# A change to a kernel

A Trainium2 kernel in raw Bass. Each change is traced through the code before it is run; then its result is given, and at the end why.

## The inputs

From the reference program:

~~~python
kernel_name = 'mk_gps_d1_gnn_r16_01db31'
~~~

The reference program's inputs, by name, type and shape:

~~~text
x: float32 [3125, 256]
src: int32 [53125]
dst: int32 [53125]
edge_weight: float32 [53125]
L0_gnn_W: float32 [256, 256]
L0_gnn_b: float32 [256]
L0_mix_Wq: float32 [256, 256]
L0_mix_Wk: float32 [256, 256]
L0_mix_Wv: float32 [256, 256]
L0_mix_Wm: float32 [256, 256]
L0_mix_W1: float32 [512, 512]
L0_mix_W2: float32 [512, 256]
L0_mix_g1: float32 [256]
L0_mix_b1: float32 [256]
L0_mix_g2: float32 [256]
L0_mix_b2: float32 [256]
L0_ffn_gate_w: float32 [256, 16]
L0_ffn_gate_b: float32 [16]
L0_ffn_w1: float32 [16, 256, 512]
L0_ffn_w2: float32 [16, 256, 512]
L0_ffn_w3: float32 [16, 512, 256]
~~~

## The kernel

This version passes the check below. Parts that the changes do not touch are left out, as marked.

~~~python
from contextlib import ExitStack
import concourse.bass as bass
from concourse import mybir
ALU = mybir.AluOpType
ACT = mybir.ActivationFunctionType
F32 = mybir.dt.float32
BF16 = mybir.dt.bfloat16
I32 = mybir.dt.int32
AX = mybir.AxisListType.X
DVE = (mybir.EngineType.DVE,)
PE = (mybir.EngineType.PE,)
SP = (mybir.EngineType.SP,)
P = 128
U = 5
# ... lines 15 to 17 left out
def gps_layer(nc, x, src, dst, edge_weight, gnn_W, gnn_b, Wq, Wk, Wv, Wm, W1, W2, g1, b1, g2, b2,
              gate_w, gate_b, ew1, ew2, ew3, out):
    N, C = x.shape
    KC = C // P
    NT = -(-N // P)
    LAST = N - (NT - 1) * P
    TURNS = NT // U
    E = src.shape[0]
    GE = 25
    EP = N // GE
    NG = E // (EP * GE)
# ... lines 29 to 37 left out
    NE = gate_w.shape[1]
    EH = ew1.shape[2]
    EHC = EH // P
    ETILES = (2 * N + NE * (P - 1)) // P
# ... lines 42 to 53 stand in the diff
        def sem(name):
            return ctx.enter_context(nc.semaphore(name))
        xn = sb("xn", [P, NT, C])
        xnT = sb("xnT", [P, KC, NT * P])
# ... lines 58 to 61 left out
        iota = sb("iota", [P, P])
        iota1 = sb("iota1", [P, P])
        before = sb("before", [P, P])
        after = sb("after", [P, P])
# ... lines 66 to 80 left out
        values = sb("values", [P, U, KC, P + 1])
        KV = sb("KV", [P, KC, P + 1])
        KVd = sb("KVd", [P, KC, P + HPC])
        logits = sb("logits", [P, NT, NE])
        slots = sb("slots", [P, 2, NT], I32)
        slot_parts = sb("slot_parts", [P, 2, 2, NT], I32)
        token = sb("token", [P, NT, 2])
# ... lines 88 to 93 stand in the diff
        epsc = sb("epsc", [P, 1])
# ... lines 95 to 101 stand in the diff
        bin_f = sb("bin_f", [EP, NG * GE])
        piece = sb("piece", [EP, PIECES, NG * GE], BF16)
        in_bin = sb("in_bin", [EP, BINS, GE])
        count = sb("count", [EP, 1 + BINS * GE])
# ... lines 106 to 110 left out
        place_i = sb("place_i", [EP, 3, GE], I32)
# ... lines 112 to 116 left out
        pairs = [sb(f"pairs{h}", [1, 2, STEPS], I32) for h in range(2)]
        gather_i = [sb(f"gather_i{h}", [P, GT], I32) for h in range(2)]
# ... lines 119 to 121 left out
        hot = xn[:, :, :].rearrange("p t c -> p (t c)")[:, 0:STEPS * P].rearrange("p (k c) -> p k c", c=P)
        at = [NT * C]
        def ring(width, slots_=U, start=None):
            if start is not None:
                at[0] = start
            a = arena[:, at[0]:at[0] + slots_ * width].rearrange("p (s c) -> p s c", c=width)
            at[0] += slots_ * width
            return a
        tok = ring(C)
        feat = ring(C)
        neg = ring(C)
        wide = ring(2 * C)
        assert at[0] <= 2 * NT * C
        e_xT = ring(C, 2, 0)
        e_act = ring(EH, 2)
        e_hid = ring(EH, 2)
        e_y = ring(C, 2)
        e_space = xnT[:, :, :].rearrange("p k n -> p (k n)")
        slot_size = 2 * KC * EH + EHC * C
        e_slots = [arena[:, at[0] + s * slot_size:at[0] + (s + 1) * slot_size] for s in range(WS - 1)] + [e_space[:, 0:slot_size]]
        e_w1, e_w2, e_w3 = ([a[:, b:b + n] for a in e_slots]
                            for b, n in ((0, KC * EH), (KC * EH, KC * EH), (2 * KC * EH, EHC * C)))
        assert at[0] + (WS - 1) * slot_size <= 2 * NT * C
        e_x = e_space[:, slot_size:slot_size + WS * C].rearrange("p (s c) -> p s c", c=C)
# ... lines 146 to 151 stand in the diff
        n3 = ring(C)
# ... lines 153 to 161 stand in the diff
            for s in shape:
                n *= s
            a = arena[:, r_at[0]:r_at[0] + n]
            r_at[0] += n
# ... lines 166 to 169 left out
        bank = [psum[:, i * 512:(i + 1) * 512] for i in range(8)]
# ... lines 171 to 176 left out
        edges_loaded, weights_loaded, first_weights, zero_pad = sem("edges_loaded"), sem("weights_loaded"), sem("first_weights"), sem("zero_pad")
        consts_ready, var_ready, std_ready, xn_ready, xn_stored = sem("consts_ready"), sem("var_ready"), sem("std_ready"), sem("xn_ready"), sem("xn_stored")
        x_loaded = [sem(f"x_loaded{i}") for i in range(TURNS)]
        gnn_turned, gnnT_ready = sem("gnn_turned"), sem("gnnT_ready")
        ring_tok, ring_turned, ring_feat, ring_kept = sem("ring_tok"), sem("ring_turned"), sem("ring_feat"), sem("ring_kept")
        ring_kv, ring_v, ring_kexp, ring_k = sem("ring_kv"), sem("ring_v"), sem("ring_kexp"), sem("ring_k")
        kv_summed, kvd_ready = sem("kv_summed"), sem("kvd_ready")
        counts_ready, prefix_ready, record_ready, ordered_ready, list_ready = sem("counts_ready"), sem("prefix_ready"), sem("record_ready"), sem("ordered_ready"), sem("list_ready")
        hot_ready, met, flushed, group_added = sem("hot_ready"), sem("met"), sem("flushed"), sem("group_added")
        gathered = [[sem(f"gathered{h}_{q}") for q in range(GT // GC)] for h in range(2)]
        scaled, places_ready, slot_hot_ready = sem("scaled"), sem("places_ready"), sem("slot_hot_ready")
        x_back, x_base = sem("x_back"), sem("x_base")
        ring_q, ring_qneg, ring_qexp, ring_qelu = sem("ring_q"), sem("ring_qneg"), sem("ring_qexp"), sem("ring_qelu")
        ring_att, ring_msg, ring_msgT, ring_msgT_sb = sem("ring_att"), sem("ring_msg"), sem("ring_msgT"), sem("ring_msgT_sb")
        ring_mm, ring_n1, ring_n1T, ring_n1T_sb = sem("ring_mm"), sem("ring_n1"), sem("ring_n1T"), sem("ring_n1T_sb")
        ring_h, ring_h_sb, ring_h2, ring_h2_read = sem("ring_h"), sem("ring_h_sb"), sem("ring_h2"), sem("ring_h2_read")
        ring_nbr, ring_nbrT, ring_nbrT_sb, ring_gnn, ring_gnn_sb, ring_x1 = sem("ring_nbr"), sem("ring_nbrT"), sem("ring_nbrT_sb"), sem("ring_gnn"), sem("ring_gnn_sb"), sem("ring_x1")
        ring_n3, n3_stored, ring_n3T, ring_n3T_sb, ring_gate, logits_made = sem("ring_n3"), sem("n3_stored"), sem("ring_n3T"), sem("ring_n3T_sb"), sem("ring_gate"), sem("logits_made")
        ring_var = [sem(f"ring_var{n}") for n in range(3)]
        ring_std = [sem(f"ring_std{n}") for n in range(3)]
# ... lines 197 to 209 stand in the diff
            return t + 1
        def tile_of(a, i, j):
            return a[:].rearrange("p (a b) c -> p a b c", b=U)[:, bass.ds(i, 1), j, :].rearrange("p a c -> p (a c)")
        def xnT_of(k, i, j):
            return xnT[:, k, :].rearrange("p (a b c) -> p a b c", b=U, c=P)[:, bass.ds(i, 1), j, :].rearrange("p a c -> p (a c)")
        def edges_of(a, g):
            return a.rearrange("p (g c) -> p g c", c=GE)[:, bass.ds(g, 1), :].rearrange("p g c -> p (g c)")
# ... lines 217 to 221 left out
        def _(sp):
            sp.sem_inc(n3_stored, 16)
            for i in range(TURNS - 1):
                sp.dma_start(xn[:, i * U:(i + 1) * U, :], x_tiles[:, i * U:(i + 1) * U, :]).then_inc(x_loaded[i], 16)
            sp.dma_start(xn[:, NT - U:NT - 1, :], x_tiles[:, NT - U:NT - 1, :]).then_inc(x_loaded[TURNS - 1], 16)
            sp.wait_ge(zero_pad, 1)
            sp.dma_start(xn[0:LAST, NT - 1, :], x[(NT - 1) * P:N, :]).then_inc(x_loaded[TURNS - 1], 16)
            chunks = "(k p) n -> p k n"
            for a, b in ((gnn_raw[:, :, :], gnn_W), (wkv[:, :, 0:C], Wk), (wkv[:, :, C:2 * C], Wv)):
                sp.dma_start(a, b.rearrange(chunks, p=P)).then_inc(first_weights, 16)
            for a, b in ((src_i, src), (dst_i, dst), (wgt[:, :], edge_weight)):
                sp.dma_start(a, b.rearrange("(p c) -> p c", p=EP)).then_inc(edges_loaded, 16)
            loads = [(wq[:, :, :], Wq.rearrange(chunks, p=P)), (wm[:, :, :], Wm.rearrange(chunks, p=P)),
                     (w1[:, :, :], W1.rearrange(chunks, p=P)),
                     (w2[:, :, :], W2.rearrange(chunks, p=P)), (gw[:, :, :], gate_w.rearrange(chunks, p=P)),
                     (g2r[:, :], g2.rearrange("(a c) -> a c", a=1).to_broadcast([P, C])),
                     (bias_row[:, 0, :], b2.rearrange("(a c) -> a c", a=1).to_broadcast([P, C])),
                     (bias_row[:, 1, :], gnn_b.rearrange("(a c) -> a c", a=1).to_broadcast([P, C])),
                     (gate_row[:, :], gate_b.rearrange("(a c) -> a c", a=1).to_broadcast([P, NE]))]
            for a, b in loads:
                sp.dma_start(a, b).then_inc(weights_loaded, 16)
            with nc.allow_non_contiguous_dma(reason="two short columns"):
                for k in range(KC):
                    sp.dma_start(g1c[:, k:k + 1], g1[k * P:(k + 1) * P].rearrange("(p a) -> p a", a=1)).then_inc(weights_loaded, 16)
                    sp.dma_start(b1c[:, k:k + 1], b1[k * P:(k + 1) * P].rearrange("(p a) -> p a", a=1)).then_inc(weights_loaded, 16)
            sp.wait_ge(xn_ready, TURNS)
# ... lines 248 to 253 stand in the diff
                else:
# ... lines 255 to 261 stand in the diff
                for a, tiles, rest in ((x_again, x_tiles, x), (xn_again, xn_tiles, xn_rows)):
                    sp.dma_start(a[:, 0:U - 1, :], tiles[:, i * U:i * U + U - 1, :]).then_inc(x_back, 16)
                    if i < TURNS - 1:
                        sp.dma_start(a[:, U - 1, :], tiles[:, i * U + U - 1, :]).then_inc(x_back, 16)
                    else:
                        sp.dma_start(a[0:LAST, U - 1, :], rest[(NT - 1) * P:N, :]).then_inc(x_back, 16)
                if i >= 1:
                    store_n3(i - 1)
            store_n3(TURNS - 1)
            def e_owner(q, s):
                return nc.values_load(owner[0:1, :].rearrange("p (a b) -> p a b", b=WS)[:, bass.ds(q, 1), s], engines=SP,
                                   min_val=0, max_val=NE - 1,
                                   skip_runtime_bounds_check_because="it is a minimum with NE - 1 of a count")
            def e_load_weights(e, s, kinds):
                for w, b, k in kinds:
                    sp.dma_start(w[s].rearrange("p (k n) -> p k n", k=k),
                                 b.rearrange("e (k p) n -> e p k n", p=P)[bass.ds(e, 1), :, :, :].rearrange("e p k n -> (e p) k n"))\
                        .then_inc(e_weights[s], 16)
            up, down = ((e_w1, ew1, KC), (e_w2, ew2, KC)), ((e_w3, ew3, EHC),)
            sp.wait_ge(slots_ready, 1)
            sp.wait_ge(n3_stored, 16 + 16 * TURNS + 16)
# ... lines 283 to 288 stand in the diff
                    n = q * WS + s
                    e = e_owner(q, s)
                    sp.wait_ge(e_h2, n - WS + 3)
                    sp.nop(nofuse=True)
                    e_load_weights(e, s, up)
# ... lines 294 to 317 stand in the diff
                act.wait_ge(var_ready, i + 1)
                act.activation(x_root[:, 0, own], x_stat[:, own, 7], ACT.Sqrt, bias=epsc[:, 0:1]).then_inc(std_ready, 1)
            def slot_hot(g, part=0, parts=1):
                own = slice(part * GE // parts, (part + 1) * GE // parts)
# ... lines 322 to 324 left out
                for c in range(own.start, own.stop):
                    act.activation(in_slot[:, c, :], iota[0:EP, :], ACT.Abs, bias=place_f[:, 0, c:c + 1])
# ... lines 327 to 330 left out
            def kv_rows(i):
                act.wait_ge(xn_ready, i + 1)
                for j in range(U):
                    act.wait_ge(ring_turned, free(i * U + j))
                    act.activation(tok[:, j, :], xn[:, i * U + j, :], ACT.Copy).then_inc(ring_tok, 1)
            def kv_features(i):
                for j in range(U):
                    t = i * U + j
                    act.wait_ge(ring_turned, ready(t))
                    act.wait_ge(ring_kept, free(t))
                    act.activation(feat[:, j, :], bank[j][:, 0:C], ACT.Copy).then_inc(ring_feat, 1)
# ... lines 342 to 349 left out
            act.activation(gnnT[:, :, :], bank[5][:, :].rearrange("p (k n) -> p k n", k=KC), ACT.Copy).then_inc(gnnT_ready, 1)
            for i in range(TURNS):
                if i + 1 < TURNS:
                    kv_rows(i + 1)
                for j in range(U):
                    act.wait_ge(ring_kv, ready(i * U + j))
# ... lines 356 to 358 left out
                    act.activation(values[:, j, :, 0:P], bank[j][:, C:2 * C].rearrange("p (m c) -> p m c", m=KC), ACT.Copy).then_inc(ring_v, 1)
# ... lines 360 to 387 left out
            act.wait_ge(group_added, NG)
            def q_exp(i, j):
                act.wait_ge(ring_qneg, ready(i * U + j))
                act.nop(nofuse=True)
                act.activation(neg[:, j, :], neg[:, j, :], ACT.Exp).then_inc(ring_qexp, 1)
            def copy_out(i, j, produced, b, to, done):
                act.wait_ge(produced, ready(i * U + j))
                act.nop(nofuse=True)
                act.activation(to, bank[b][:, 0:C], ACT.Copy).then_inc(done, 1)
# ... lines 397 to 402 left out
            def std(n, i, j):
                act.wait_ge(ring_var[n], ready(i * U + j))
                act.nop(nofuse=True)
                act.activation(stat[:, n, j, 8:9], stat[:, n, j, 7:8], ACT.Sqrt, bias=epsc[:, 0:1]).then_inc(ring_std[n], 1)
            def n1_turned(i, j):
                act.wait_ge(ring_n1T, ready(i * U + j))
# ... lines 409 to 413 left out
            def hidden(i, j):
                act.wait_ge(ring_h, ready(i * U + j))
# ... lines 416 to 442 left out
            with act.Fori(1, TURNS) as i:
                dense(i, i - 1)
            for j in range(U + 1):
                if j < U:
                    std(2, TURNS - 1, j)
                if j >= 1:
                    n3_turned(TURNS - 1, j - 1)
            act.wait_ge(logits_neg, 1)
            act.activation(logits[:, :, :], logits[:, :, :], ACT.Exp).then_inc(exp_ready, 1)
            for c in range(2):
                act.wait_ge(etiles_made, c + 1)
                act.activation(numbered[:, c, :, 0, :], in_etile[:, c, :, :], ACT.Copy, scale=token[:, 0, 0:1]).then_inc(row_numbers, 1)
            act.preload_act_table(ACT.Silu)
            with act.Fori(0, ETILES // 2) as i:
                for h in range(2):
                    n = 2 * i + h
                    act.wait_ge(e_h1, n + 3)
# ... lines 460 to 480 stand in the diff
            pool.memset(ones[:, :], 1.0)
            pool.memset(zero[:, :], 0.0)
            pool.memset(ident[:, :], 0.0)
            pool.memset(before[:, :], 1.0)
            pool.memset(after[:, :], 1.0)
            pool.memset(valid[:, :], 1.0)
            pool.memset(values[:, :, :, :], 1.0)
# ... lines 488 to 491 left out
            pool.affine_select(out=ident[:, :], in_=ident[:, :], compare_op=ALU.not_equal, fill=1.0, base=0,
                               pattern=[[-1, P]], channel_multiplier=1)
            pool.affine_select(out=before[:, :], in_=before[:, :], compare_op=ALU.is_gt, fill=0.0, base=0,
                               pattern=[[1, P]], channel_multiplier=-1)
            pool.affine_select(out=after[:, :], in_=after[:, :], compare_op=ALU.is_gt, fill=0.0, base=0,
                               pattern=[[-1, P]], channel_multiplier=1)
            pool.affine_select(out=valid[:, NT - 1:NT], in_=valid[:, NT - 1:NT], compare_op=ALU.is_gt, fill=0.0, base=LAST,
                               pattern=[[0, 1]], channel_multiplier=-1)
# ... lines 500 to 506 stand in the diff
                pool.wait_ge(list_ready, g + 1)
                if not first:
                    pool.wait_ge(group_added, g - 1)
                pool.nop(nofuse=True)
                for t in range(GT):
                    pool.indirect_dma_start(rows[h][:, t, :], None, xn_rows,
                                            bass.IndirectOffsetOnAxis(ap=gather_i[h][:, t:t + 1], axis=0)).then_inc(gathered[h][t // GC], 16)
            def keep_features(i):
                for j in range(U):
                    pool.wait_ge(ring_feat, ready(i * U + j))
# ... lines 517 to 521 left out
            with pool.Fori(0, TURNS - 1) as i:
# ... lines 523 to 526 left out
            keep_features(TURNS - 1)
# ... lines 528 to 530 left out
            with pool.Fori(0, (NG - 3) // 2) as i:
# ... lines 532 to 537 left out
            def base(i):
# ... lines 539 to 542 left out
                for j in range(U):
                    pool.tensor_tensor(x_again[:, j, :], x_again[:, j, :], bias_row[:, 0, :], ALU.add)
                pool.drain()
                for j in range(U):
                    pool.tensor_tensor(x_again[:, j, :], x_again[:, j, :], xn_again[:, j, :], ALU.add)
                pool.drain()
                for j in range(U):
                    pool.wait_ge(ring_gnn_sb, ready(i * U + j))
                    pool.nop(nofuse=True)
                    pool.tensor_tensor(x_again[:, j, :], x_again[:, j, :], nbr[:, j, :], ALU.add).then_inc(x_base, 1)
                pool.drain()
            pool.wait_ge(group_added, NG)
            with pool.Fori(0, TURNS) as i:
                base(i)
            for c in range(2):
                pool.wait_ge(etiles_made, c + 1)
                pool.tensor_tensor(numbered[:, c, :, 1, :], in_etile[:, c, :, :],
                                   token[:, :, 1].unsqueeze(2).to_broadcast([P, NT, ETILES]), ALU.mult).then_inc(tile_numbers, 1)
            def e_gather(s):
                pool.indirect_dma_start(e_x[:, s, :], None, n3_rows, bass.IndirectOffsetOnAxis(ap=e_at[:, s:s + 1], axis=0))\
                    .then_inc(e_rows[s], 16)
            pool.wait_ge(tokens_ready, 1)
            pool.wait_ge(n3_stored, 16 + 16 * TURNS + 16)
            pool.tensor_copy(e_at[:, :], token_of[:, 0:WS])
# ... lines 567 to 578 stand in the diff
                    pool.nop(nofuse=True)
# ... lines 580 to 603 stand in the diff
                      ring_nbrT, ring_gnn, ring_n3T):
                pe.sem_inc(s, U)
            for s in (e_turned, e_h1, e_h2, e_out):
                pe.sem_inc(s, 2)
# ... lines 608 to 632 left out
            def kv_turn(i):
                for j in range(U):
                    pe.wait_ge(ring_tok, ready(i * U + j))
# ... lines 636 to 640 left out
            for i in range(TURNS):
# ... lines 642 to 648 left out
                for j in range(U):
                    pe.wait_ge(ring_feat, ready(i * U + j))
# ... lines 651 to 659 left out
                for j in range(U):
                    t = i * U + j
                    pe.wait_ge(ring_k, ready(t))
                    tokens = P if t < NT - 1 else LAST
# ... lines 664 to 705 left out
            pe.wait_ge(group_added, NG)
            def query(i, j):
                pe.wait_ge(ring_h2_read, free(i * U + j))
                pe.wait_ge(ring_kept, ready(i * U + j))
# ... lines 710 to 715 left out
            def turn_nbr(i, j):
                pe.wait_ge(ring_nbr, ready(i * U + j))
                pe.nop(nofuse=True)
                turn(j, nbr, 5 + j % 2).then_inc(ring_nbrT, 1)
            def project_nbr(i, j):
                pe.wait_ge(ring_nbrT_sb, ready(i * U + j))
# ... lines 722 to 727 left out
            def attend(i, j):
                pe.wait_ge(ring_qelu, ready(i * U + j))
# ... lines 730 to 734 left out
            def turn_msg(i, j):
                pe.wait_ge(ring_msg, ready(i * U + j))
                pe.nop(nofuse=True)
                turn(j, tok).then_inc(ring_msgT, 1)
            def merge(i, j):
                pe.wait_ge(ring_msgT_sb, ready(i * U + j))
                pe.nop(nofuse=True)
                project(j, wm, C).then_inc(ring_mm, 1)
            def turn_n1(i, j):
                pe.wait_ge(ring_n1, ready(i * U + j))
                pe.nop(nofuse=True)
                turn(j, tok).then_inc(ring_n1T, 1)
            def hidden(i, j):
                pe.wait_ge(ring_n1T_sb, ready(i * U + j))
# ... lines 749 to 755 left out
            def hidden_down(i, j):
                pe.wait_ge(ring_h_sb, ready(i * U + j))
# ... lines 758 to 762 left out
            def turn_n3(i, j):
                pe.wait_ge(ring_n3, ready(i * U + j))
                pe.nop(nofuse=True)
                turn(j, n3, 5 + j % 2).then_inc(ring_n3T, 1)
            def gate(i, j):
                pe.wait_ge(ring_n3T_sb, ready(i * U + j))
# ... lines 769 to 801 left out
            with pe.Fori(1, TURNS) as i:
                dense(i, i - 1)
            for step, j in ((turn_n3, 0), (turn_n3, 1), (gate, 0), (turn_n3, 2), (gate, 1), (turn_n3, 3), (gate, 2),
                            (turn_n3, 4), (gate, 3), (gate, 4)):
                step(TURNS - 1, j)
# ... lines 807 to 809 left out
            for c in range(2):
                for s in (places_made, row_numbers, tile_numbers):
                    pe.wait_ge(s, c + 1)
                for t in range(NT):
                    tokens = P if t < NT - 1 else LAST
                    last = pe.matmul(bank[6][:, 0:2 * ETILES], in_place[0:tokens, c, t, :],
# ... lines 816 to 821 stand in the diff
                pe.wait_ge(e_feat, n + 1)
                pe.nop(nofuse=True)
                for k in range(KC):
                    last = pe.transpose(bank[4 + h][:, k * P:(k + 1) * P], e_x[:, s, k * P:(k + 1) * P], ident[:, :])
# ... lines 826 to 838 left out
            def e_down(n, s):
                h = s % 2
                pe.wait_ge(e_hidden, n + 3)
                pe.wait_ge(e_out_sb, n + 1)
# ... lines 843 to 850 left out
            with pe.Fori(0, ETILES // WS - 1) as q:
                for s in range(WS):
                    e_up(q * WS + s + 1, q + (s + 1) // WS, (s + 1) % WS)
                    e_turn(q * WS + s + 2, q + (s + 2) // WS, (s + 2) % WS)
                    e_down(q * WS + s, s)
            q = ETILES // WS - 1
            for s in range(WS):
                if s + 1 < WS:
                    e_up(q * WS + s + 1, q, s + 1)
                if s + 2 < WS:
                    e_turn(q * WS + s + 2, q, s + 2)
                e_down(q * WS + s, s)
        @block.vector
        def _(dve):
# ... lines 865 to 871 stand in the diff
            for i in range(TURNS + 1):
                if i < TURNS:
                    dve.wait_ge(x_loaded[i], 16 if i < TURNS - 1 else 32)
                    for t in range(i * U, (i + 1) * U):
                        dve.bn_stats(x_stat[:, t, 0:6], xn[:, t, :])
# ... lines 877 to 880 left out
                if i >= 1:
# ... lines 882 to 885 left out
                    for t in range((i - 1) * U, i * U):
                        last = dve.tensor_scalar(xn[:, t, :], xn[:, t, :], x_stat[:, t, 6:7], x_root[:, 1, t:t + 1],
                                                 ALU.subtract, ALU.mult)
                    last.then_inc(xn_ready, 1)
            def count_bins(g):
                dve.tensor_tensor(in_bin[:, :, :], edges_of(bin_f[:, :], g).unsqueeze(1).to_broadcast([EP, BINS, GE]),
                                  iota[0:EP, 0:BINS].unsqueeze(2).to_broadcast([EP, BINS, GE]), ALU.is_equal)
                dve.drain()
                flat = in_bin[:, :, :].rearrange("p b c -> p (b c)")
                dve.tensor_tensor_scan(count[:, 1:1 + BINS * GE], flat, flat, 0.0, ALU.add, ALU.max).then_inc(counts_ready, 1)
            def find_places(g):
# ... lines 897 to 912 left out
                dve.tensor_scalar(place_f[:, 0, :], place_i[:, 2, :], -1.0, None, ALU.mult).then_inc(places_ready, 1)
# ... lines 914 to 943 left out
            def make_hot(h):
                for s in range(STEPS // SU):
                    own = slice(s * SU, (s + 1) * SU)
                    dve.tensor_tensor(hot[:, own, :], iota1[:, :].unsqueeze(1).to_broadcast([P, SU, P]),
                                      node[h][:, own].unsqueeze(2).to_broadcast([P, SU, P]), ALU.is_equal).then_inc(hot_ready, 1)
# ... lines 949 to 968 left out
            def keys(i):
                for j in range(U):
                    dve.wait_ge(ring_kexp, ready(i * U + j))
                    dve.scalar_tensor_tensor(wide[:, j, 0:C], bank[j][:, 0:C], 0.0, neg[:, j, :], ALU.max, ALU.add).then_inc(ring_k, 1)
# ... lines 973 to 999 left out
            dve.wait_ge(kv_summed, TURNS)
# ... lines 1001 to 1011 left out
            dve.wait_ge(ring_tok, ready(NT - 1))
# ... lines 1013 to 1019 left out
            def queries(i):
                for j in range(U + 2):
                    if j < U:
                        dve.wait_ge(ring_q, ready(i * U + j))
                        dve.nop(nofuse=True)
                        dve.tensor_scalar(neg[:, j, :], bank[j][:, 0:C], 0.0, None, ALU.min).then_inc(ring_qneg, 1)
                    if j >= 2:
                        t = j - 2
                        dve.wait_ge(ring_qexp, ready(i * U + t))
                        dve.nop(nofuse=True)
                        dve.scalar_tensor_tensor(wide[:, t, 0:C], bank[t][:, 0:C], 0.0, neg[:, t, :], ALU.max, ALU.add).then_inc(ring_qelu, 1)
            def messages(i):
                for j in range(U + 2):
# ... lines 1033 to 1046 left out
                    if j < U:
                        dve.wait_ge(ring_att, ready(i * U + j))
# ... lines 1049 to 1053 left out
            def layer_norm(n, i, produced, source, result):
                for j in range(U + 2):
                    if j < U:
                        if produced is not None:
                            dve.wait_ge(produced, ready(i * U + j))
                            dve.nop(nofuse=True)
                        dve.bn_stats(stat[:, n, j, 0:6], source(j))
                    if 1 <= j < U + 1:
                        dve.wait_ge(ring_std[n], ready(i * U + j - 1))
# ... lines 1063 to 1079 left out
            def residual(i):
                def result(j):
# ... lines 1082 to 1085 left out
                    if j >= 2:
# ... lines 1087 to 1089 left out
                        dve.scalar_tensor_tensor(tile_of(xn, i, t), tok[:, t, :], stat[:, 1, t, 9:10], x_again[:, t, :], ALU.mult, ALU.add)\
                            .then_inc(ring_x1, 1)
                return result
            def last_norm_and_gate(i):
# ... lines 1094 to 1097 left out
                x1 = lambda j: tile_of(xn, i, j)
# ... lines 1099 to 1101 left out
                dve.tensor_tensor(logits[:, :, :].rearrange("p (a b) e -> p a b e", b=U)[:, bass.ds(i, 1), :, :]
                                  .rearrange("p a b e -> p (a b) e"),
                                  bank[7][:, 0:U * NE].rearrange("p (b e) -> p b e", b=U),
                                  gate_row[:, :].unsqueeze(1).to_broadcast([P, U, NE]), ALU.add).then_inc(logits_made, 1)
# ... lines 1106 to 1128 left out
            dve.tensor_tensor(logits[:, :, :], logits[:, :, :], wide_of(top), ALU.subtract).then_inc(logits_neg, 1)
            dve.wait_ge(exp_ready, 1)
            dve.tensor_reduce(total, logits[:, :, :], AX, ALU.add)
# ... lines 1132 to 1134 left out
            dve.tensor_tensor(logits[:, :, :], logits[:, :, :], wide_of(total), ALU.mult)
            dve.drain()
            for c, chosen in ((0, hot1), (1, hot2)):
                dve.tensor_reduce(gates[:, c, :], logits[:, :, :], AX, ALU.max)
                dve.drain()
                dve.tensor_tensor(cand, logits[:, :, :], wide_of(gates[:, c, :]), ALU.not_equal)
                dve.drain()
                dve.scalar_tensor_tensor(cand, cand, float(NE), iota_e, ALU.mult, ALU.add)
# ... lines 1143 to 1147 left out
                if c == 0:
                    dve.scalar_tensor_tensor(logits[:, :, :], hot1, -2.0, logits[:, :, :], ALU.mult, ALU.add)
                    dve.drain()
            dve.tensor_tensor(total, gates[:, 0, :], gates[:, 1, :], ALU.add)
            dve.drain()
            dve.reciprocal(total, total)
# ... lines 1154 to 1159 stand in the diff
            dve.tensor_tensor(cand, hot1, hot2, ALU.add)
            dve.drain()
            dve.tensor_tensor(taken, cand.rearrange(by_expert), valid[:, :].unsqueeze(1).to_broadcast([P, NE, NT]), ALU.mult)
            dve.memset(run[:, 0:1], 0.0)
            dve.drain()
            flat = taken.rearrange("p e t -> p (e t)")
            dve.tensor_tensor_scan(run[:, 1:1 + NE * NT], flat, flat, 0.0, ALU.add, ALU.max)
# ... lines 1167 to 1169 left out
            dve.tensor_tensor(tiny[:, 0, 0:NE], end, begin, ALU.subtract).then_inc(choice_counts, 1)
            dve.wait_ge(choice_prefix, 1)
            tiles_i = routing(NE, dt=I32)
            dve.tensor_scalar(tiles_i, bank[7][:, 32:32 + NE], float(P - 1), None, ALU.add)
# ... lines 1174 to 1178 left out
            dve.tensor_tensor_scan(tiny[:, 2, 0:NE], tiny[:, 1, 0:NE], tiny[:, 1, 0:NE], 0.0, ALU.add, ALU.max)
            dve.drain()
            dve.tensor_tensor(tiny[:, 3, 0:NE], tiny[:, 2, 0:NE], tiny[:, 1, 0:NE], ALU.subtract)
            dve.drain()
            dve.scalar_tensor_tensor(tiny[:, 3, 0:NE], tiny[:, 3, 0:NE], float(P), begin, ALU.mult, ALU.subtract)
# ... lines 1184 to 1187 left out
            dve.tensor_tensor(spot, spot, tiny[:, 3, 0:NE].unsqueeze(2).to_broadcast([P, NE, NT]), ALU.add)
            dve.drain()
            for c, chosen in ((0, hot1), (1, hot2)):
                dve.tensor_tensor(taken, spot, chosen.rearrange(by_expert), ALU.mult)
                dve.drain()
                dve.tensor_reduce(first, taken.rearrange("p e t -> p t e"), AX, ALU.add)
                dve.drain()
                dve.tensor_copy(slots[:, c, :], first)
                dve.drain()
            over = routing(ETILES, NE)
            dve.tensor_tensor(over[0:1], tiny[0:1, 2, 0:NE].unsqueeze(1).to_broadcast([1, ETILES, NE]),
                              iota[0:1, 0:ETILES].unsqueeze(2).to_broadcast([1, ETILES, NE]), ALU.is_le)
            dve.drain()
            last_of = routing(ETILES)
            dve.tensor_reduce(last_of[0:1], over[0:1], AX, ALU.add)
            dve.drain()
            dve.tensor_scalar(last_of[0:1], last_of[0:1], float(NE - 1), None, ALU.min)
# ... lines 1205 to 1207 left out
            dve.tensor_scalar(slot_parts[:, 0, :, :], slots[:, :, :], P - 1, None, ALU.bitwise_and)
            dve.tensor_scalar(slot_parts[:, 1, :, :], slots[:, :, :], 7, None, ALU.arith_shift_right)
            dve.drain()
            for part, to, n, done in ((1, in_etile, ETILES, etiles_made), (0, in_place, P, places_made)):
# ... lines 1212 to 1224 stand in the diff
                dve.nop(nofuse=True)
                dve.tensor_copy(e_xT[:, h, :], bank[4 + h][:, 0:C]).then_inc(e_feat, 1)
            def e_gated(n, h):
                dve.wait_ge(e_silu, n + 3)
                dve.wait_ge(e_h2, n + 3)
                dve.wait_ge(e_out, n + 1)
                dve.nop(nofuse=True)
                dve.tensor_tensor(e_hid[:, h, :], bank[2 + h][:, :], e_act[:, h, :], ALU.mult).then_inc(e_hidden, 1)
# ... lines 1233 to 1241 stand in the diff
            for h in range(2):
                e_gated(h + 1, 1 - h)
                e_feature(h + 2, h)
                e_result(h, None, h)
            with dve.Fori(1, ETILES // 2 - 1) as i:
                for h in range(2):
                    e_gated(2 * i + h + 1, 1 - h)
                    e_feature(2 * i + h + 2, h)
                    e_result(2 * i + h, i, h)
# ... lines 1251 to 1272 stand in the diff
_OUTS = [((3125, 256), 'float32')]
def kernel(**inputs):
    import numpy as _np
    import concourse.bacc as _bacc
# ... lines 1277 to 1280 left out
    for name in _INS:
        a = _np.ascontiguousarray(inputs[name])
        arrays[f"in_{name}_dram"] = a
        args.append(nc.dram_tensor(f"in_{name}_dram", a.shape, _mybir.dt.from_np(a.dtype), kind="ExternalInput").ap())
    for i, (shape, dtype) in enumerate(_OUTS):
        dt = _mybir.dt.from_np(_np.dtype(dtype))
        args.append(nc.dram_tensor(f"out_{i}_dram", shape, dt, kind="ExternalOutput").ap())
# ... lines 1288 to 1290 left out
~~~

## The check

Each version is built for the chip and then run in the instruction-level simulator with its race detector on. The run must end, and the outputs must be finite and agree with the reference within bounds. A version can fail by a data race, a semaphore race, a deadlock, NaN or inf, wrong values, a read of memory that it has not written, or a refusal by the build. The simulator fills memory that was never written with NaN and refuses most reads of bytes that still belong to an earlier tile. The race detector takes semaphore waits and drains, with what follows from them, as order. Queue order serves between TensorE's matmuls and transposes, except in the row-tile case below; on another engine it does not order a compute instruction's write after an earlier compute instruction's read, whatever the distance. It also counts as data races, when nothing orders them, two engines on one PSUM bank and 32-partition quadrant, reads included; two matmuls from different row tiles of one tiling mode into one bank and quadrant; and two Pool instructions in which different Q7 cores both read or both write the same 16 partitions, the cores being counted from each operand's start partition. A wait on an engine's compute instruction covers its earlier compute instructions. Most reads of SBUF or PSUM bytes last written under another tensor's name are refused, padding included.

## Change 1, to the kernel above

~~~diff
--- before.py
+++ after.py
@@ -42,12 +42,11 @@
     HD = C // HEADS
     HPC = P // HD
     WS = 4
-    DT = 6
     assert NT == U * TURNS and EP * GE * NG == E and STEPS % SU == 0 and ETILES % WS == 0
-    assert NG % 2 == 1 and (NT - 1) % DT == 0
+    assert NG % 2 == 1
     xn_rows = nc.dram_tensor("xn_rows", [N, C], F32).ap()
     n3_rows = nc.dram_tensor("n3_rows", [N, C], F32).ap()
-    expert_rows = nc.dram_tensor("expert_rows", [ETILES * P, C], F32).ap()
+    sum_rows = nc.dram_tensor("sum_rows", [N + P, C], F32).ap()
     with ExitStack() as ctx:
         def sb(name, shape, dt=F32):
             return ctx.enter_context(nc.sbuf_tensor(name, shape, dt))
@@ -88,6 +87,8 @@
         token_tile = sb("token_tile", [P, ETILES])
         token_of = sb("token_of", [P, ETILES], I32)
         e_at = sb("e_at", [P, WS], I32)
+        back_to = sb("back_to", [P, 2], I32)
+        spare_row = sb("spare_row", [P, 1])
         gates = sb("gates", [P, 2, NT])
         owner = sb("owner", [1, ETILES], I32)
         tiny = sb("tiny", [P, 8, 32])
@@ -95,7 +96,6 @@
         x_stat = sb("x_stat", [P, NT, 8])
         x_root = sb("x_root", [P, 2, NT])
         stat = sb("stat", [P, 3, U, 10])
-        s_at = sb("s_at", [P, DT, 2], I32)
         edge_i = sb("edge_i", [EP, 3, NG * GE], I32)
         src_i, dst_i, part_i = edge_i[:, 0, :], edge_i[:, 1, :], edge_i[:, 2, :]
         wgt = sb("wgt", [EP, NG * GE])
@@ -146,6 +146,12 @@
         in_place = agg[:, :, :].rearrange("p t c -> p (t c)")[:, 0:NT * P].bitcast(BF16).rearrange("p (a t s) -> p a t s", a=2, s=P)
         in_etile = e_space[:, 0:NT * ETILES].bitcast(BF16).rearrange("p (a t n) -> p a t n", a=2, n=ETILES)
         numbered = e_space[:, NT * ETILES:3 * NT * ETILES].bitcast(BF16).rearrange("p (a t b n) -> p a t b n", a=2, b=2, n=ETILES)
+        spare = values[:, :, :, :].rearrange("p u k c -> p (u k c)")
+        back_at = spare[:, 0:ETILES].bitcast(I32)
+        unused, slot_gate = spare[:, ETILES:2 * ETILES], spare[:, 2 * ETILES:3 * ETILES]
+        gate_rest = spare[:, 3 * ETILES:3 * ETILES + 2 * NT].rearrange("p (a t) -> p a t", a=2)
+        gate_piece = spare[:, 3 * ETILES + 2 * NT:3 * ETILES + 5 * NT].bitcast(BF16).rearrange("p (a n t) -> p a n t", a=2, n=3)
+        gated = xn[:, :, :].rearrange("p t c -> p (t c)")[:, 0:3 * NT * ETILES].bitcast(BF16).rearrange("p (a t b n) -> p a t b n", a=2, b=3, n=ETILES)
         x_again = ring(C, U, 0)
         nbr = ring(C)
         xn_again = ring(C)
@@ -153,9 +159,6 @@
         nbrT = ring(C, 2)
         n3T = ring(C, 2)
         assert at[0] <= NT * C
-        c_y1 = ring(C, DT, 0)
-        c_y2 = ring(C, DT)
-        c_out = ring(C, DT)
         r_at = [0]
         def routing(*shape, dt=F32):
             n = 1
@@ -197,13 +200,12 @@
         logits_neg, exp_ready, choice_counts, choice_prefix, slots_ready = sem("logits_neg"), sem("exp_ready"), sem("choice_counts"), sem("choice_prefix"), sem("slots_ready")
         etiles_made, row_numbers, tile_numbers = sem("etiles_made"), sem("row_numbers"), sem("tile_numbers")
         places_made, tokens_summed, tokens_ready = sem("places_made"), sem("tokens_summed"), sem("tokens_ready")
-        s_copied = sem("s_copied")
         e_weights = [sem(f"e_weights{s}") for s in range(WS)]
         e_rows = [sem(f"e_rows{s}") for s in range(WS)]
         e_turned, e_feat, e_h1, e_h2, e_silu, e_hidden, e_out, e_out_sb = (
             sem("e_turned"), sem("e_feat"), sem("e_h1"), sem("e_h2"), sem("e_silu"), sem("e_hidden"), sem("e_out"), sem("e_out_sb"))
-        e_stored = [sem("e_stored0"), sem("e_stored1")]
-        y_gathered, y_summed, y_stored = [sem(f"y_gathered{n}") for n in range(DT)], sem("y_summed"), [sem(f"y_stored{n}") for n in range(DT)]
+        e_added = sem("e_added")
+        x1_stored, gates_made, gates_summed, gates_ready, out_written = sem("x1_stored"), sem("gates_made"), sem("gates_summed"), sem("gates_ready"), sem("out_written")
         def ready(t):
             return t + 1 + U
         def free(t):
@@ -248,6 +250,12 @@
             sp.dma_start(xn_rows[0:(NT - 1) * P, :].rearrange("(t p) c -> p t c", p=P), xn[:, 0:NT - 1, :]).then_inc(xn_stored, 16)
             sp.dma_start(xn_rows[(NT - 1) * P:N, :], xn[0:LAST, NT - 1, :]).then_inc(xn_stored, 16)
             def store_n3(i):
+                sp.wait_ge(ring_x1, ready(i * U + U - 1))
+                if i < TURNS - 1:
+                    sp.dma_start(sum_tiles[:, i * U:(i + 1) * U, :], xn[:, i * U:(i + 1) * U, :]).then_inc(x1_stored, 16)
+                else:
+                    sp.dma_start(sum_tiles[:, i * U:NT - 1, :], xn[:, i * U:NT - 1, :]).then_inc(x1_stored, 16)
+                    sp.dma_start(sum_rows[(NT - 1) * P:N, :], xn[0:LAST, NT - 1, :]).then_inc(x1_stored, 16)
                 sp.wait_ge(ring_n3, ready(i * U + U - 1))
                 if i < TURNS - 1:
                     sp.dma_start(n3_tiles[:, i * U:(i + 1) * U, :], n3[:, :, :]).then_inc(n3_stored, 16)
@@ -255,7 +263,7 @@
                     sp.dma_start(n3_tiles[:, i * U:NT - 1, :], n3[:, 0:U - 1, :]).then_inc(n3_stored, 16)
                     sp.dma_start(n3_rows[(NT - 1) * P:N, :], n3[0:LAST, U - 1, :]).then_inc(n3_stored, 16)
             sp.wait_ge(group_added, NG)
-            xn_tiles, n3_tiles = (a[0:(NT - 1) * P, :].rearrange("(t p) c -> p t c", p=P) for a in (xn_rows, n3_rows))
+            xn_tiles, n3_tiles, sum_tiles = (a[0:(NT - 1) * P, :].rearrange("(t p) c -> p t c", p=P) for a in (xn_rows, n3_rows, sum_rows))
             for i in range(TURNS):
                 if i >= 1:
                     sp.wait_ge(ring_x1, ready(i * U - 1))
@@ -283,6 +291,7 @@
             for s in range(WS):
                 if s == WS - 1:
                     sp.wait_ge(tokens_ready, 1)
+                    sp.wait_ge(gates_made, 6)
                 e_load_weights(e_owner(0, s), s, up + down)
             with sp.Fori(1, ETILES // WS) as q:
                 for s in range(WS):
@@ -294,24 +303,20 @@
                     sp.wait_ge(e_out, n - WS + 3)
                     sp.nop(nofuse=True)
                     e_load_weights(e, s, down)
-            with sp.Fori(0, (NT - 1) // DT) as i:
-                for n in range(DT):
-                    sp.wait_ge(y_summed, i * DT + n + 1 + DT)
-                    sp.nop(nofuse=True)
-                    sp.dma_start(out[0:(NT - 1) * P, :].rearrange("(a b p) c -> a b p c", b=DT, p=P)[bass.ds(i, 1), n, :, :]
-                                 .rearrange("a p c -> (a p) c"), c_out[:, n, :]).then_inc(y_stored[n], 16)
-            sp.wait_ge(y_summed, NT + DT)
-            sp.dma_start(out[(NT - 1) * P:N, :], c_out[0:LAST, 0, :]).then_inc(y_stored[0], 16)
-            for n in range(DT):
-                sp.wait_ge(y_stored[n], 16 + 16 * (NT - 1) // DT + (16 if n == 0 else 0))
+            body = (NT - 1) * P
+            rest = "n c -> (n c)"
+            sp.wait_ge(e_added, 16 + 16 * ETILES)
+            sp.dma_start(out[0:body, :].rearrange("(p t) c -> p (t c)", p=P),
+                         sum_rows[0:body, :].rearrange("(p t) c -> p (t c)", p=P)).then_inc(out_written, 16)
+            sp.dma_start(out[body:N, :].rearrange(rest).rearrange("(a b) -> a b", a=16),
+                         sum_rows[body:N, :].rearrange(rest).rearrange("(a b) -> a b", a=16)).then_inc(out_written, 16)
+            sp.wait_ge(out_written, 32)
         @block.scalar
         def _(act):
             for s in (ring_tok, ring_feat, ring_v, ring_kexp, ring_qexp, ring_msgT_sb, ring_n1T_sb,
                       ring_h_sb, ring_nbrT_sb, ring_gnn_sb, ring_n3T_sb, *ring_std):
                 act.sem_inc(s, U)
             act.sem_inc(e_silu, 2)
-            for n in range(DT):
-                act.sem_inc(y_stored[n], 16)
             act.wait_ge(consts_ready, 1)
             def x_roots(i):
                 own = slice(i * U, (i + 1) * U)
@@ -460,21 +465,11 @@
                     act.wait_ge(e_hidden, n + 1)
                     act.nop(nofuse=True)
                     act.activation(e_act[:, h, :], bank[h][:, :], ACT.Silu).then_inc(e_silu, 1)
-            def at_slots(n, tile):
-                act.activation(s_at[:, n, :], tile, ACT.Copy).then_inc(s_copied, 1)
-            for n in range(DT):
-                at_slots(n, slots[:, :, n])
-            with act.Fori(1, (NT - 1) // DT) as i:
-                for n in range(DT):
-                    act.wait_ge(y_gathered[n], 32 * i)
-                    act.nop(nofuse=True)
-                    at_slots(n, slots[:, :, 0:NT - 1].rearrange("p c (a b) -> p c a b", b=DT)[:, :, bass.ds(i, 1), n].rearrange("p c a -> p (c a)"))
-            act.wait_ge(y_gathered[0], 32 * (NT - 1) // DT)
-            at_slots(0, slots[:, :, NT - 1])
         @block.gpsimd
         def _(pool):
             for s in (ring_kept, ring_nbr):
                 pool.sem_inc(s, U)
+            pool.sem_inc(e_added, 16)
             pool.memset(xn[:, NT - 1, :], 0.0)
             pool.drain().then_inc(zero_pad, 1)
             pool.memset(epsc[:, :], LN_EPS)
@@ -500,7 +495,8 @@
             pool.iota(iota1[:, :], [[1, P]], base=1, channel_multiplier=0, allow_small_or_imprecise_dtypes=True)
             pool.iota(iota[:, :], [[1, P]], base=0, channel_multiplier=0, allow_small_or_imprecise_dtypes=True)
             pool.iota(token[:, :, 0], [[0, NT]], base=0, channel_multiplier=1, allow_small_or_imprecise_dtypes=True)
-            pool.iota(token[:, :, 1], [[1, NT]], base=0, channel_multiplier=0, allow_small_or_imprecise_dtypes=True)
+            pool.iota(token[:, :, 1], [[1, NT]], base=1, channel_multiplier=0, allow_small_or_imprecise_dtypes=True)
+            pool.iota(spare_row[:, :], [[0, 1]], base=N + P, channel_multiplier=1, allow_small_or_imprecise_dtypes=True)
             pool.iota(boundary[:, :], [[P, STEPS]], base=0, channel_multiplier=-P, allow_small_or_imprecise_dtypes=True)
             pool.drain().then_inc(consts_ready, 1)
             def gather(g, h, first):
@@ -567,12 +563,17 @@
             pool.drain()
             for s in range(WS):
                 e_gather(s)
-            def e_store(q, s):
+            pool.wait_ge(x1_stored, 16 * TURNS + 16)
+            def e_add(q, s):
                 h = s % 2
+                pool.wait_ge(e_added, 16 * WS * q + 16 * s + 16)
+                pool.nop(nofuse=True)
+                pool.tensor_copy(back_to[:, h:h + 1], back_at[:, :].rearrange("p (a b) -> p a b", b=WS)[:, bass.ds(q, 1), s])
+                pool.drain()
                 pool.wait_ge(e_out_sb, q * WS + s + 3)
                 pool.nop(nofuse=True)
-                pool.dma_start(expert_rows.rearrange("(a b p) c -> a b p c", b=WS, p=P)[bass.ds(q, 1), s, :, :]
-                               .rearrange("a p c -> (a p) c"), e_y[:, h, :]).then_inc(e_stored[h], 16)
+                pool.indirect_dma_start(sum_rows, bass.IndirectOffsetOnAxis(ap=back_to[:, h:h + 1], axis=0), e_y[:, h, :], None,
+                                        compute_op=ALU.add).then_inc(e_added, 16)
             with pool.Fori(0, ETILES // WS - 1) as q:
                 for s in range(WS):
                     pool.wait_ge(e_turned, q * WS + s + 3)
@@ -580,24 +581,9 @@
                     pool.tensor_copy(e_at[:, s:s + 1], token_of[:, :].rearrange("p (a b) -> p a b", b=WS)[:, bass.ds(q + 1, 1), s])
                     pool.drain()
                     e_gather(s)
-                    e_store(q, s)
+                    e_add(q, s)
             for s in range(WS):
-                e_store(ETILES // WS - 1, s)
-            def collect(n, rows_n):
-                for c, y in ((0, c_y1), (1, c_y2)):
-                    pool.indirect_dma_start(y[0:rows_n, n, :], None, expert_rows,
-                                            bass.IndirectOffsetOnAxis(ap=s_at[0:rows_n, n, c:c + 1], axis=0)).then_inc(y_gathered[n], 16)
-            for h in range(2):
-                pool.wait_ge(e_stored[h], 16 * ETILES // 2)
-            with pool.Fori(0, (NT - 1) // DT) as i:
-                for n in range(DT):
-                    pool.wait_ge(s_copied, i * DT + n + 1)
-                    pool.wait_ge(y_summed, i * DT + n + 1)
-                    pool.nop(nofuse=True)
-                    collect(n, P)
-            pool.wait_ge(s_copied, NT)
-            pool.wait_ge(y_summed, NT)
-            collect(0, LAST)
+                e_add(ETILES // WS - 1, s)
         @block.tensor
         def _(pe):
             for s in (ring_turned, ring_kv, ring_q, ring_att, ring_msgT, ring_mm, ring_n1T, ring_h, ring_h2,
@@ -816,6 +802,14 @@
                                      numbered[0:tokens, c, t, :, :].rearrange("p b n -> p (b n)"),
                                      start=(c == 0 and t == 0), stop=(c == 1 and t == NT - 1))
             last.then_inc(tokens_summed, 1)
+            for c in range(2):
+                pe.wait_ge(gates_made, 3 * c + 3)
+                for t in range(NT):
+                    tokens = P if t < NT - 1 else LAST
+                    last = pe.matmul(bank[7][:, 64:64 + 3 * ETILES], in_place[0:tokens, c, t, :],
+                                     gated[0:tokens, c, t, :, :].rearrange("p b n -> p (b n)"),
+                                     start=(c == 0 and t == 0), stop=(c == 1 and t == NT - 1))
+            last.then_inc(gates_summed, 1)
             def e_turn(n, q, s):
                 h = s % 2
                 pe.wait_ge(e_rows[s], 16 * q + 16)
@@ -865,7 +859,6 @@
             for s in (ring_k, ring_qneg, ring_qelu, ring_msg, ring_n1, ring_h2_read, ring_x1, ring_n3, *ring_var):
                 dve.sem_inc(s, U)
             dve.sem_inc(logits_made, 1)
-            dve.sem_inc(y_summed, DT)
             dve.sem_inc(flushed, BANKS)
             for s in (e_feat, e_hidden, e_out_sb):
                 dve.sem_inc(s, 2)
@@ -1154,6 +1147,14 @@
             dve.drain()
             for c in range(2):
                 dve.tensor_tensor(gates[:, c, :], gates[:, c, :], total, ALU.mult)
+            dve.drain()
+            dve.tensor_copy(gate_rest[:, :, :], gates[:, :, :])
+            for n in range(3):
+                dve.drain()
+                dve.tensor_copy(gate_piece[:, :, n, :], gate_rest[:, :, :])
+                if n < 2:
+                    dve.drain()
+                    dve.tensor_tensor(gate_rest[:, :, :], gate_rest[:, :, :], gate_piece[:, :, n, :], ALU.subtract)
             taken = routing(NE, NT)
             run = routing(1 + NE * NT)
             by_expert = "p t e -> p e t"
@@ -1212,13 +1213,31 @@
                 for c in range(2):
                     dve.tensor_tensor(to[:, c, :, :], slot_parts[:, part, c, :].unsqueeze(2).to_broadcast([P, NT, n]),
                                       iota[:, 0:n].unsqueeze(1).to_broadcast([P, NT, n]), ALU.is_equal).then_inc(done, 1)
+            def gated_slots(c):
+                for n in range(3):
+                    dve.tensor_tensor(gated[:, c, :, n, :], in_etile[:, c, :, :],
+                                      gate_piece[:, c, n, :].unsqueeze(2).to_broadcast([P, NT, ETILES]), ALU.mult).then_inc(gates_made, 1)
+            dve.wait_ge(x1_stored, 16 * TURNS + 16)
+            dve.drain()
+            gated_slots(0)
             dve.wait_ge(tokens_summed, 1)
-            dve.tensor_copy(token_tile[:, :], bank[6][:, ETILES:2 * ETILES])
-            dve.drain()
-            dve.scalar_tensor_tensor(token_of[:, :], token_tile[:, :], float(P), bank[6][:, 0:ETILES], ALU.mult, ALU.add)
+            dve.tensor_scalar(token_tile[:, :], bank[6][:, ETILES:2 * ETILES], -1.0, None, ALU.add)
+            dve.drain()
+            dve.scalar_tensor_tensor(token_tile[:, :], token_tile[:, :], float(P), bank[6][:, 0:ETILES], ALU.mult, ALU.add)
+            dve.drain()
+            dve.tensor_scalar(token_of[:, :], token_tile[:, :], 0.0, None, ALU.max)
             dve.drain().then_inc(tokens_ready, 1)
-            def dense_of(a, i, n):
-                return a[:, 0:NT - 1, :].rearrange("p (a b) c -> p a b c", b=DT)[:, bass.ds(i, 1), n, :].rearrange("p a c -> p (a c)")
+            gated_slots(1)
+            dve.tensor_scalar(unused[:, :], token_tile[:, :], 0.0, None, ALU.is_lt)
+            dve.drain()
+            dve.scalar_tensor_tensor(back_at[:, :], unused[:, :], spare_row[:, 0:1], token_tile[:, :], ALU.mult, ALU.add)
+            dve.wait_ge(gates_summed, 1)
+            summed = bank[7][:, 64:64 + 3 * ETILES].rearrange("p (b n) -> p b n", b=3)
+            dve.tensor_copy(slot_gate[:, :], summed[:, 2, :])
+            for n in (1, 0):
+                dve.drain()
+                dve.tensor_tensor(slot_gate[:, :], summed[:, n, :], slot_gate[:, :], ALU.add)
+            dve.drain()
             def e_feature(n, h):
                 dve.wait_ge(e_turned, n + 3)
                 dve.wait_ge(e_h2, n + 1)
@@ -1233,9 +1252,11 @@
             def e_result(n, n_half, h):
                 dve.wait_ge(e_out, n + 3)
                 if n_half is not None:
-                    dve.wait_ge(e_stored[h], 16 * n_half)
+                    dve.wait_ge(e_added, 32 * n_half + 16 * h)
                 dve.nop(nofuse=True)
-                dve.tensor_copy(e_y[:, h, :], bank[6 + h][:, 0:C]).then_inc(e_out_sb, 1)
+                gate_of = (slot_gate[:, n:n + 1] if isinstance(n, int) else
+                           slot_gate[:, :].rearrange("p (a b) -> p a b", b=2)[:, bass.ds(n_half, 1), h])
+                dve.tensor_scalar(e_y[:, h, :], bank[6 + h][:, 0:C], gate_of, None, ALU.mult).then_inc(e_out_sb, 1)
             e_feature(0, 0)
             e_gated(0, 0)
             e_feature(1, 1)
@@ -1251,22 +1272,6 @@
             e_gated(ETILES - 1, 1)
             e_result(ETILES - 2, ETILES // 2 - 1, 0)
             e_result(ETILES - 1, ETILES // 2 - 1, 1)
-            def combine(n, rows_n, x1, g_1, g_2):
-                dve.scalar_tensor_tensor(c_out[0:rows_n, n, :], c_y1[0:rows_n, n, :], g_1, x1, ALU.mult, ALU.add)
-                dve.drain()
-                dve.scalar_tensor_tensor(c_out[0:rows_n, n, :], c_y2[0:rows_n, n, :], g_2, c_out[0:rows_n, n, :], ALU.mult, ALU.add)\
-                    .then_inc(y_summed, 1)
-            def gate_of(c, i, n):
-                return gates[:, c, 0:NT - 1].rearrange("p (a b) -> p a b", b=DT)[:, bass.ds(i, 1), n]
-            with dve.Fori(0, (NT - 1) // DT) as i:
-                for n in range(DT):
-                    dve.wait_ge(y_gathered[n], 32 * i + 32)
-                    dve.wait_ge(y_stored[n], 16 * i + 16)
-                    dve.nop(nofuse=True)
-                    combine(n, P, dense_of(xn, i, n), gate_of(0, i, n), gate_of(1, i, n))
-            dve.wait_ge(y_gathered[0], 32 * ((NT - 1) // DT) + 32)
-            dve.wait_ge(y_stored[0], 16 * (NT - 1) // DT + 16)
-            combine(0, LAST, xn[0:LAST, NT - 1, :], gates[0:LAST, 0, NT - 1:NT], gates[0:LAST, 1, NT - 1:NT])
 _INS = ['x', 'src', 'dst', 'edge_weight', 'L0_gnn_W', 'L0_gnn_b', 'L0_mix_Wq', 'L0_mix_Wk', 'L0_mix_Wv', 'L0_mix_Wm',
         'L0_mix_W1', 'L0_mix_W2', 'L0_mix_g1', 'L0_mix_b1', 'L0_mix_g2', 'L0_mix_b2', 'L0_ffn_gate_w', 'L0_ffn_gate_b',
         'L0_ffn_w1', 'L0_ffn_w2', 'L0_ffn_w3']
~~~

### Trace

1. Hunks in order.
- Header: `DT` goes; `sum_rows` [N+P, C] in DRAM replaces `expert_rows`.
- New SBUF `back_to` [P,2] and `spare_row` [P,1]; `s_at` goes.
- Views: `spare` over `values` (`back_at`, `unused`, `slot_gate`, `gate_rest`, `gate_piece`); `gated` over `xn`.
- `c_y1`, `c_y2`, `c_out` go.
- Semaphores: `s_copied`, `e_stored`, `y_*` go; `e_added`, `x1_stored`, `gates_made`, `gates_summed`, `gates_ready`, `out_written` come.
- SP: `store_n3` also stores x1 into `sum_rows`; weights of slot 3 wait for `gates_made`; the tail becomes two DRAM copies.
- ACT: the slot copies go.
- Pool: `e_added` seeded with 16, tile numbers from base 1, `spare_row`, `e_add` for `e_store`, `collect` gone.
- PE: second sum into bank 7, columns 64 up.
- DVE: gate pieces, `gated_slots`, token arithmetic, `back_at`, `slot_gate`, scaling in `e_result`; `combine` gone.

2. Shapes. N = 3125 and C = 256 give NT = 25, TURNS = 5, LAST = 53. With 8 experts ETILES is 7266 // 128 = 56. `values` has 5·2·129 = 1290 floats per partition; `spare` needs 3·56 + 5·25 = 293. `gated` needs 3·25·56 = 4200 of the 6400 in `xn`. Bank 7 columns 64 to 232 fit 512. With 64 tiles all of these still fit.

3. Are the x1 stores counted right? `store_n3` makes four single stores and one pair: 6·16 = 96. The waits on `16 * TURNS + 16` ask 96. Each store waits for `ring_x1` at i·5+10, seeded with 5, so tile 4 of turn i is written. The DVE overwrites `xn` by `gated_slots(0)` after this wait and a drain. That closes the overwrite against the DMA reads.

4. Is `values` free when `gate_rest` is written? Its PE readers are finished at `dve.wait_ge(kv_summed, TURNS)`, far earlier in the same DVE stream, and the ACT and Pool writes precede those reads. The tensor name remains `values`, which Pool memset whole. The piece loop drains between each dependent pair, and three bf16 pieces restore a gate closely.

5. Token arithmetic. A used slot of tile t, row p sums to t+1 and p: (t+1−1)·128 + p is the token. An unused slot gives −128, `token_of` clamps it to 0, and `back_at` = (N+P+p) − 128 = N + p, inside the N+P rows. Within one expert tile each token is named once and the spare rows are distinct per partition, so the Trainium skill's DMA page has its unique indices.

6. `e_added`: seed 16, then 16 per DMA. `e_add(q, s)` with n = 4q+s waits for 16n+16: n = 0 asks 16, n = 1 asks 32, n = 55 asks 896. So only one accumulate is in flight, which is what the DMA page demands for accumulating DMAs on the same bytes. `e_result(n)` waits for 32·n_half + 16h = 16n, reached when DMA n−2 has finished reading `e_y[h]`. SP's last wait is 16 + 16·56 = 912, met exactly. `back_to[:, h]` is rewritten only after DMA n−1, so after n−2.

7. PE second sum: `pe.wait_ge(gates_made, 3 * c + 3)` asks 3 and 6; DVE increments three times per call. `gated_slots(1)` comes after `tokens_ready` and does not wait for `gates_summed`, while PE's earlier `tokens_summed` needs nothing from it, so no cycle. The bank 7 read waits for `gates_summed`. Slot 3 weights overwrite `in_etile` only after `gates_made` 6, when the DVE has read it last. `e_x` starts at `slot_size`, past the copies the DVE still needs unless EH is very small.

8. Who orders the new read of `back_at` on Pool? The writer is DVE:
`dve.drain().then_inc(tokens_ready, 1)`, `gated_slots(1)`, `dve.tensor_scalar(unused...)`, `dve.drain()`, `dve.scalar_tensor_tensor(back_at...)`. No increment hangs on the last instruction. The next DVE signals a reader could use are `e_feat` and later ones, from `e_feature(0, 0)` on.
The reader is Pool in `e_add`:
`pool.wait_ge(e_added, ...)`, nop, `pool.tensor_copy(back_to[:, h:h + 1], back_at...)`, drain, and only then `pool.wait_ge(e_out_sb, q * WS + s + 3)`.
The `e_out_sb` wait would cover `back_at`, but it stands after the read and guards only the DMA.

9. Do Pool's earlier waits cover the first trip, q = 0, s = 0? `tokens_ready` 1 covers DVE up to the drain before `gated_slots(1)`: not `back_at`. `x1_stored` is from SP. `e_added` ≥ 16 is Pool's own seed. There is also `pool.wait_ge(e_turned, q * WS + s + 3)`, which asks 3: seed 2 plus PE's `e_turn(0)`.

10. What does `e_turn(0)` stand behind? On PE it follows the gate sum, which waited for `gates_made` 6, the last instruction of `gated_slots(1)`. That lies before `unused` and `back_at`. Its own waits are `e_rows[0]` ≥ 16, a Pool gather, and `e_feat` ≥ 1, already met by the seed 2. Could the hidden prologue put a later DVE signal in front? The first increment of `e_feat` comes from `e_feature(0, 0)`, which itself waits for `e_turned` 3; requiring it before `e_turn(0)` would be a cycle. So the chain DVE → PE → Pool ends at `gates_made` 6.

11. By numbers: after `gates_made` reaches 6, PE runs matmuls and a transpose and posts `e_turned` = 3; Pool copies an `e_at` column, gathers, and reads `back_at` column 0. DVE meanwhile runs `unused`, a drain and the write of `back_at`. The DVE usually wins in time, but no wait or drain joins the two. The bytes are shared SBUF bytes on different engines: a read after write with no order. The second trip asks `e_turned` 4, also reachable without DVE if PE turns tile 1 early; later trips are covered, since the preceding trip waited for `e_out_sb` 3, which comes after `back_at`.

12. `slot_gate` is read only by the DVE after a drain, so it is ordered. Pool's `e_y` read is behind `e_out_sb`.

13. Remaining: rows N to N+P−1 of `sum_rows` have no writer in the change, yet unused slots accumulate onto them, so the DMA reads unwritten DRAM. The results never reach `out`, which copies rows 0 to N only. This could be a second fault, met at the first tile with an unused slot. It comes after the first `back_at` copy, which precedes every accumulate.

14. Tail copies: 3072 rows split over 128 partitions, and 53·256 = 13568 divides by 16. `gates_ready` is never used, harmless.

15. Weighing: the unordered `back_at` read in `e_add(0, 0)` exists on every schedule as a missing order and is met before any accumulate; the unwritten spare rows rank second. The forecast is that the race detector reports Pool's `tensor_copy` from `back_at` against DVE's `scalar_tensor_tensor` into it.

Verdict before the run: it fails with a data race (chance of passing: 8 in 100).

### Result

The version failed with a data race.

~~~text
RaceCondition: Single-core race (core 0)
READ(values) without proper synchronization with prior op WRITE(values) which is DVE instruction #1492, but this READ is only synchronized with DVE instructions through #1490.
Prior Instruction I-12769 : DVE TensorScalarPtr out=[dt.int32@values_set:[[1290, 128], [1, 64]]] in=[dt.float32@values_set+64:[[1290, 128], [1, 64]], dt.float32@spare_row_set:[[1, 128], [1, 1]], dt.float32@token_tile_set:[[64, 128], [1, 64]]] op0=AluOpType.mult reverse0=False op1=AluOpType.add reverse1=False apply_transpose=False is_tensor_scalar_addr=False is_scalar_tensor_tensor=True is_tensor_tensor_scan=False negate_second_output=False 
Current Instruction I-2013 :  PL TensorCopy out=[dt.int32@back_to_set:[[2, 128], [1, 1]]] in=[dt.int32@values_set:R[Pool_tmp_2016][[1290, 128], [4, 1]]] 
~~~

## Trying a fix

Steps 8 to 11 found it: DVE #1492, I-12769, writes `back_at` in `values`; Pool's `tensor_copy`, I-2013, reads it ordered only through #1490. A repair needs a completion increment on that write and a Pool wait before the first `e_add`; the declared, unused `gates_ready` serves.

~~~diff
--- before.py
+++ after.py
@@ -565,4 +565,5 @@
                 e_gather(s)
             pool.wait_ge(x1_stored, 16 * TURNS + 16)
+            pool.wait_ge(gates_ready, 1)
             def e_add(q, s):
                 h = s % 2
@@ -1231,5 +1232,5 @@
             dve.tensor_scalar(unused[:, :], token_tile[:, :], 0.0, None, ALU.is_lt)
             dve.drain()
-            dve.scalar_tensor_tensor(back_at[:, :], unused[:, :], spare_row[:, 0:1], token_tile[:, :], ALU.mult, ALU.add)
+            dve.scalar_tensor_tensor(back_at[:, :], unused[:, :], spare_row[:, 0:1], token_tile[:, :], ALU.mult, ALU.add).then_inc(gates_ready, 1)
             dve.wait_ge(gates_summed, 1)
             summed = bank[7][:, 64:64 + 3 * ETILES].rearrange("p (b n) -> p b n", b=3)
~~~

The wait stands before every `e_add`, so one increment covers all columns of `back_at`. No cycle follows: the DVE reaches that write without needing `e_added` or anything else Pool does after the new wait, and the first gathers are already issued. No space is added. The remaining risk is step 13: unused slots accumulate onto rows of `sum_rows` from N up that no printed line writes, which a check of DRAM reads might refuse. Chance of passing: 82 in 100.

The patched version stopped with an error in the simulator.

~~~text
RuntimeError: Attempt to update semaphore #211 e_added in software dma but it must start at 0 and instead its value is 16
~~~

### A second try, on top of the first

The first fault is gone: the run stops no more at the `back_at` read, and another fault it hid shows. Semaphore #211, `e_added`, stands at 16 when the first accumulate, a software DMA, is to update it; such a semaphore must start at 0. The change's `pool.sem_inc(e_added, 16)` set it to 16. That seed must go, and every count falls by 16: Pool waits for 16n before tile n, the DVE for 16(n−1), which is DMA n−2 finished, and SP for 16·ETILES. `e_rows`, also raised by Pool's DMAs, has no seed. The next accumulates also read the spare rows of `sum_rows` that no printed line writes (step 13): a DRAM copy of 128 rows of `x` fills them, and raises both `x1_stored` totals by 16.

~~~diff
--- before.py
+++ after.py
@@ -257,4 +257,5 @@
                     sp.dma_start(sum_tiles[:, i * U:NT - 1, :], xn[:, i * U:NT - 1, :]).then_inc(x1_stored, 16)
                     sp.dma_start(sum_rows[(NT - 1) * P:N, :], xn[0:LAST, NT - 1, :]).then_inc(x1_stored, 16)
+                    sp.dma_start(sum_rows[N:N + P, :], x[0:P, :]).then_inc(x1_stored, 16)
                 sp.wait_ge(ring_n3, ready(i * U + U - 1))
                 if i < TURNS - 1:
@@ -306,5 +307,5 @@
             body = (NT - 1) * P
             rest = "n c -> (n c)"
-            sp.wait_ge(e_added, 16 + 16 * ETILES)
+            sp.wait_ge(e_added, 16 * ETILES)
             sp.dma_start(out[0:body, :].rearrange("(p t) c -> p (t c)", p=P),
                          sum_rows[0:body, :].rearrange("(p t) c -> p (t c)", p=P)).then_inc(out_written, 16)
@@ -470,5 +471,4 @@
             for s in (ring_kept, ring_nbr):
                 pool.sem_inc(s, U)
-            pool.sem_inc(e_added, 16)
             pool.memset(xn[:, NT - 1, :], 0.0)
             pool.drain().then_inc(zero_pad, 1)
@@ -564,9 +564,9 @@
             for s in range(WS):
                 e_gather(s)
-            pool.wait_ge(x1_stored, 16 * TURNS + 16)
+            pool.wait_ge(x1_stored, 16 * TURNS + 32)
             pool.wait_ge(gates_ready, 1)
             def e_add(q, s):
                 h = s % 2
-                pool.wait_ge(e_added, 16 * WS * q + 16 * s + 16)
+                pool.wait_ge(e_added, 16 * WS * q + 16 * s)
                 pool.nop(nofuse=True)
                 pool.tensor_copy(back_to[:, h:h + 1], back_at[:, :].rearrange("p (a b) -> p a b", b=WS)[:, bass.ds(q, 1), s])
@@ -1219,5 +1219,5 @@
                     dve.tensor_tensor(gated[:, c, :, n, :], in_etile[:, c, :, :],
                                       gate_piece[:, c, n, :].unsqueeze(2).to_broadcast([P, NT, ETILES]), ALU.mult).then_inc(gates_made, 1)
-            dve.wait_ge(x1_stored, 16 * TURNS + 16)
+            dve.wait_ge(x1_stored, 16 * TURNS + 32)
             dve.drain()
             gated_slots(0)
@@ -1254,5 +1254,5 @@
                 dve.wait_ge(e_out, n + 3)
                 if n_half is not None:
-                    dve.wait_ge(e_added, 32 * n_half + 16 * h)
+                    dve.wait_ge(e_added, 32 * n_half + 16 * h - 16)
                 dve.nop(nofuse=True)
                 gate_of = (slot_gate[:, n:n + 1] if isinstance(n, int) else
~~~

`e_added` starts at 0 and only the accumulates raise it. The first Pool wait asks 0 and passes; later ones still admit one accumulate at a time. The DVE's first asks 16 for tile 2, met by DMA 0. `x1_stored` reaches 112: four stores, a pair and the filler. The spare rows hold finite values and never reach `out`. Left-over risk: the build or the simulator may refuse the zero wait or the accumulating scatter itself. Chance of passing: 77 in 100.

The patched version passed the check.

The pass bears out `gates_ready` and the counts of `e_added` without the seed; the patched version was not run on a chip. The patch cures both reported faults and keeps the change. The filler copy into the spare rows came in the same run, so its need is not proven. The DVE's wait of `16 * TURNS + 32` also covers that filler, more than its overwrite of `xn` needs. The first try's "needs a completion increment on that write" was too strict: by the code, moving the `e_out_sb` wait of `e_add` above its `tensor_copy` would also order the read (not run).

## Why change 1 failed

For the first fault the check's rule decides: semaphore waits and drains make order, and a wait on an engine's compute instruction covers its earlier compute instructions. Before the change there was no `back_at`: `e_store` took its rows from the loop counter, the reads of `token_of` stood behind `tokens_ready`, and the later gathers waited for `s_copied`. The Trainium skill's architecture page agrees that engines run independently and that unsynchronised access is a real hazard, so a chip could read stale bytes of `values` in place of the row indices (not run).

The second fault has its own rule, on the Trainium skill's DMA page: a DMA's semaphore must be 0 at its first DMA use. The message applies it to a software DMA; `n3_stored`, which SP seeds with 16 and raises by its own DMAs, passes the check. The seed bought a nonzero first wait at that price. Without it a wait for 0 passes at once, and each later count is the number of finished accumulates times 16. The removed `e_stored` pair took no printed seed: its first DVE wait was skipped by `n_half is not None`.

The trace in hindsight. The forecast was right, by steps 8 to 10, which followed the latest chain into Pool and ended it at `gates_made` 6.

Step 11 is right about the first read but wrongly leaves the second exposed: "The second trip asks `e_turned` 4, also reachable without DVE". Trip 0 already waited for `e_out_sb` 3, seed 2 plus `e_result(0)`, so only the first read is exposed.

Step 2's 8 experts were a guess. The first message shows ETILES 64, so step 6's "16 + 16·56 = 912" is 1040, and its top wait 1024, with the seed. Step 6 added up the seeded counts without asking whether a software DMA's semaphore may be seeded; that was the second fault, and step 15 ranked the spare rows there instead. In the patched version the last count is 16·64 = 1024.



The printed runs leave step 13's doubt open: the patched version fills the spare rows.

To carry over. When a change adds a table written on one engine and read on another, find the increment at or after the last write of the bytes read (on a compute instruction or a drain, or behind a wait or drain that covers the write) that the reader awaits, directly or through other engines' waits, before its first read of them; a wait standing after the read, or one posted earlier in the writer's stream, gives no order. When it adds a semaphore that a software DMA raises, check that it starts at 0 before adding up its counts.
